# A change to a kernel

A Trainium2 kernel in Tile. Each change is traced through the code before it is run; then its result is given, and at the end why.

## The inputs

The reference program's inputs, by name, type and shape:

~~~text
x: float32 [3125, 256]
src: int32 [50000]
dst: int32 [50000]
edge_attr_64: float32 [50000, 64]
edge_weight: float32 [50000]
L0_gnn_W: float32 [256, 256]
L0_gnn_att_src: float32 [8, 32]
L0_gnn_att_dst: float32 [8, 32]
L0_gnn_bias: float32 [256]
L0_gnn_ln_w: float32 [256]
L0_gnn_ln_b: float32 [256]
L0_ffn_router_w: float32 [8, 256]
L0_ffn_w1: float32 [8, 256, 256]
L0_ffn_b1: float32 [8, 256]
L0_ffn_w2: float32 [8, 256, 256]
L0_ffn_b2: float32 [8, 256]
L1_gnn_W1: float32 [256, 576]
L1_gnn_b1: float32 [256]
L1_gnn_W2: float32 [256, 256]
L1_gnn_b2: float32 [256]
L1_gnn_W_ih: float32 [768, 256]
L1_gnn_b_ih: float32 [768]
L1_gnn_W_hh: float32 [768, 256]
L1_gnn_b_hh: float32 [768]
L1_ffn_router_w: float32 [32, 256]
L1_ffn_router_b: float32 [32]
L1_ffn_W1: float32 [32, 256, 64]
L1_ffn_b1: float32 [32, 64]
L1_ffn_W2: float32 [32, 64, 256]
L1_ffn_b2: float32 [32, 256]
L2_gnn_weight: float32 [256, 256]
L2_gnn_bias: float32 [256]
L2_ffn_Wr: float32 [256, 8]
L2_ffn_br: float32 [8]
L2_ffn_W1: float32 [8, 256, 256]
L2_ffn_b1: float32 [8, 256]
L2_ffn_g1: float32 [8, 256]
L2_ffn_be1: float32 [8, 256]
L2_ffn_m1: float32 [8, 256]
L2_ffn_v1: float32 [8, 256]
L2_ffn_W2: float32 [8, 256, 256]
L2_ffn_b2: float32 [8, 256]
L2_ffn_g2: float32 [8, 256]
L2_ffn_be2: float32 [8, 256]
L2_ffn_m2: float32 [8, 256]
L2_ffn_v2: float32 [8, 256]
L2_ffn_Wo: float32 [8, 256, 256]
L2_ffn_bo: float32 [8, 256]
L3_gnn_c1_w1: float32 [256, 256]
L3_gnn_c1_b1: float32 [256]
L3_gnn_c1_w2: float32 [256, 256]
L3_gnn_c1_b2: float32 [256]
L3_gnn_c1_g: float32 [256]
L3_gnn_c1_b: float32 [256]
L3_gnn_bn1_g: float32 [256]
L3_gnn_bn1_b: float32 [256]
L3_gnn_c2_w1: float32 [256, 256]
L3_gnn_c2_b1: float32 [256]
L3_gnn_c2_w2: float32 [256, 256]
L3_gnn_c2_b2: float32 [256]
L3_gnn_c2_g: float32 [256]
L3_gnn_c2_b: float32 [256]
L3_gnn_bn2_g: float32 [256]
L3_gnn_bn2_b: float32 [256]
L3_ffn_gate_w: float32 [256, 16]
L3_ffn_gate_b: float32 [16]
L3_ffn_w1: float32 [16, 256, 512]
L3_ffn_b1: float32 [16, 512]
L3_ffn_w2: float32 [16, 512, 256]
L3_ffn_b2: float32 [16, 256]
L3_ffn_gamma: float32 [256]
L3_ffn_beta: float32 [256]
~~~

## The kernel

This version passes the check below. Parts that the changes do not touch are left out, as marked.

~~~python
from contextlib import ExitStack, contextmanager, nullcontext
import concourse.bass as bass
import concourse.tile as tile
from concourse import bass_isa, mybir
from concourse._compat import with_exitstack
from concourse.masks import make_identity
F32 = mybir.dt.float32
BF16 = mybir.dt.bfloat16
I32 = mybir.dt.int32
U32 = mybir.dt.uint32
AF = mybir.ActivationFunctionType
OP = mybir.AluOpType
AX = mybir.AxisListType
PSUM = bass.MemoryType.PSUM
P = 128
N = 3125
D = 256
E = 50000
NT = 25
NR = NT * P
LAST = N - (NT - 1) * P
G = 8
NG = 49
NE = NG * G * P
ET = NG * G
K = 2
TR = NR + P
W = D + 8
HEADS = 8
BLOCKS = [(s, min(512, NR - s)) for s in range(0, NR, 512)]
# ... lines 31 to 33 left out
GF = 14
def tiles(k, n, T):
    return (k * N - n) // T + n
SLOTS = max(T * tiles(k, n, T) for k, n, T in ((2, 8, 256), (1, 32, 128), (2, 16, 256)))
# ... lines 38 to 40 left out
W_FIRST = [max(0, int(_edge(t, -1) // P)) for t in range(NT)]
W_LAST = [min(ET - 1, int(-(-_edge(t + 1, 1) // P)) - 1) for t in range(NT)]
W_LAST[NT - 1] = ET - 1
WIN = [[t for t in range(NT) if W_FIRST[t] <= i <= W_LAST[t]] for i in range(ET)]
BT = 18
# ... lines 46 to 51 left out
B_FULL = [int(_count(t, -1) // P) for t in range(NT)]
RUNS = []
for _i in range(ET):
    if RUNS and WIN[_i] == RUNS[-1][2]:
        RUNS[-1][1] = _i + 1
    else:
        RUNS.append([_i, _i + 1, WIN[_i]])
# ... lines 59 to 61 left out
def gnn_ffn_kernel(ctx: ExitStack, tc: tile.TileContext, I: dict, out: bass.AP):
    nc = tc.nc
    V, S, PE = nc.vector, nc.scalar, nc.tensor
# ... lines 65 to 74 stand in the diff
    iota32 = const.tile([P, 32], F32, name="iota32")
    nc.gpsimd.iota(iota32, pattern=[[1, 32]], base=0, channel_multiplier=0,
                   allow_small_or_imprecise_dtypes=True)
    ones1 = const.tile([1, P], F32, name="ones1")
    V.memset(ones1, 1.0)
    zero = const.tile([P, W], F32, name="zero")
    V.memset(zero, 0.0)
    x = const.tile([P, NT, D], F32, name="x")
# ... lines 83 to 96 stand in the diff
    nc.gpsimd.iota(iota256, pattern=[[1, 2 * P]], base=0, channel_multiplier=0,
                   allow_small_or_imprecise_dtypes=True)
    node_id = const.tile([P, NT], F32, name="node_id")
    nc.gpsimd.iota(node_id, pattern=[[P, NT]], base=0, channel_multiplier=1,
                   allow_small_or_imprecise_dtypes=True)
    iota1 = const.tile([P, P], F32, name="iota1")
    nc.gpsimd.iota(iota1, pattern=[[1, P]], base=1, channel_multiplier=0, allow_small_or_imprecise_dtypes=True)
    valid = const.tile([P, NT], F32, name="valid")
    V.tensor_scalar(valid, node_id, N - 0.5, None, op0=OP.is_lt)
    upper = const.tile([P, P], F32, name="upper")
    V.memset(upper, 1.0)
    nc.gpsimd.affine_select(out=upper, in_=upper, compare_op=OP.is_gt, fill=0.0, base=0,
# ... lines 109 to 116 stand in the diff
    sloc = const.tile([P, ET], F32, name="sloc")
# ... lines 118 to 123 stand in the diff
        V.tensor_tensor(dloc, colf["dst"], dloc, op=OP.subtract)
        V.tensor_tensor(wid, dloc, wid, op=OP.is_lt)
        V.scalar_tensor_tensor(wid, dloc, 0.0, wid, op0=OP.is_ge, op1=OP.mult)
        ok = p.tile([P, 1], F32, name="win_ok")
        V.tensor_reduce(ok, wid, AX.X, OP.min)
        col1 = p.tile([P, 1], F32, name="win_1")
        V.memset(col1, 1.0)
        pt = ps.tile([1, 1], F32, name="win_p")
        PE.matmul(pt, ok, col1, start=True, stop=True)
        okf = p.tile([1, 1], F32, name="win_f")
        V.tensor_scalar(okf, pt, P - 0.5, None, op0=OP.is_gt)
        V.tensor_scalar(stile, colf["src"], 1.0 / P, -(P - 1.0) / (2.0 * P), op0=OP.mult, op1=OP.add)
        V.tensor_scalar(stile, stile, 1.5 * 2.0 ** 23, 1.5 * 2.0 ** 23, op0=OP.add, op1=OP.subtract)
        nc.gpsimd.iota(wid, pattern=[[P, ET]], base=0, channel_multiplier=1, allow_small_or_imprecise_dtypes=True)
        V.tensor_scalar(wid, wid, E - 0.5, float(NT), op0=OP.is_ge, op1=OP.mult)
        V.tensor_tensor(stile, stile, wid, op=OP.max)
        V.scalar_tensor_tensor(sloc, stile, -float(P), colf["src"], op0=OP.mult, op1=OP.add)
        V.tensor_scalar(sloc, sloc, 1.0, None, op0=OP.add)
        rt = p.tile([P, NT + 1], F32, name="win_rt")
# ... lines 143 to 146 left out
        po, pc = (ps.tile([P, NT + 1], F32, name="win_p" + k) for k in "oc")
        PE.matmul(pc, ones, rt, start=True, stop=True)
        PE.matmul(po, upper, rt, start=True, stop=True)
        V.scalar_tensor_tensor(sadj, iota256[:, :NT + 1], float(BT * P), po, op0=OP.mult, op1=OP.add)
        V.tensor_scalar(sadj, sadj, -1.0, None, op0=OP.add)
        lo, hi = p.tile([1, NT], F32, name="win_lo"), p.tile([1, NT], F32, name="win_hi")
        for a, b in ((0, NT - 1), (NT - 1, NT)):
            V.tensor_scalar(hi[:, a:b], pc[0:1, a:b], B_TILES[a] * P + 0.5, None, op0=OP.is_lt)
            V.tensor_scalar(lo[:, a:b], pc[0:1, a:b], B_FULL[a] * P - 0.5, None, op0=OP.is_gt)
        V.tensor_tensor(lo, lo, hi, op=OP.mult)
        V.tensor_reduce(hi[:, 0:1], lo, AX.X, OP.min)
# ... lines 158 to 166 stand in the diff
            row = (b * BT + B_FULL[b]) * P
            nc.sync.dma_start(slot_r[row:row + n * P].rearrange("(k p) w -> p k w", p=P),
                              zero[:, :D + 1].unsqueeze(1).to_broadcast([P, n, D + 1]))
    def tables(name, width):
        tabs = [tc.dram_tile([TR, width], F32, name=f"{name}{i}") for i in range(K)]
        for t in tabs:
            nc.sync.dma_start(t.rearrange("(p a) w -> p a w", p=P),
                              zero[:, :width].unsqueeze(1).to_broadcast([P, TR // P, width]))
# ... lines 175 to 183 left out
        V.tensor_tensor(r, r, v, op=OP.mult)
        V.tensor_tensor(r, r, s, op=OP.add)
        V.tensor_scalar(o, r, 0.5, None, op0=OP.mult)
    def rsqrt(pool, o, v, eps, tag):
        t = pool.tile(list(v.shape), F32, name=tag + "_e")
        V.tensor_scalar(t, v, eps, None, op0=OP.add)
        root(pool, t, t, tag)
        V.reciprocal(o, t)
    def norm_tiles(p, src, dst, t0, n):
        st = p.tile([P, n, 6], F32, name="ln_st")
        mv = p.tile([P, n, 2], F32, name="ln_mv")
        rs = p.tile([P, n], F32, name="ln_rs")
        for t in range(n):
            V.bn_stats(st[:, t], src[:, t0 + t])
            V.bn_aggr(mv[:, t], st[:, t])
        rsqrt(p, rs, mv[:, :, 1], EPS, "ln")
        for t in range(n):
            V.tensor_scalar(dst[:, t0 + t], src[:, t0 + t], mv[:, t, 0:1], rs[:, t:t + 1],
                            op0=OP.subtract, op1=OP.mult)
    def layernorm(src, dst):
        with tc.tile_pool(name="ln", bufs=1) as p:
            norm_tiles(p, src, dst, 0, NT)
    def transpose_nodes(src, dst):
        with tc.tile_pool(name="tps", bufs=3, space=PSUM) as ps:
            for s, n in BLOCKS:
                for c in range(2):
                    pt = ps.tile([P, 512], F32, name="tp")
# ... lines 211 to 215 left out
    def transposed(src):
        nonlocal xnT
        with tc.tile_pool(name="xt", bufs=1) as p:
            xnT = p.tile([P, 2, NR], F32, name="xnT")
            transpose_nodes(src, xnT)
            yield
    def load_w(pool, name, rows=2, cols=D):
        t = pool.tile([P, rows, cols], F32, name="w_" + name)
        nc.scalar.dma_start(t, I[name].rearrange("(k p) c -> p k c", p=P))
        return t
    def load_t(pool, name):
        t = pool.tile(list(I[name].shape), F32, name="a_" + name)
# ... lines 228 to 230 left out
        t = pool.tile([P, n], F32, name="b_" + name)
        nc.scalar.dma_start(t, bc_rows(I[name], n))
        return t
# ... lines 234 to 239 stand in the diff
            for g in range(NG):
                gs = slice(g * G, (g + 1) * G)
                row = p.tile([P, G, P], I32, name="e_row")
                kr = I[key + "_row"]
                nc.sync.dma_start(row.rearrange("p t j -> p (t j)"),
# ... lines 245 to 284 left out
    def window_sums(width, messages, scaled, consume):
        with tc.tile_pool(name="wedge", bufs=2) as p, \
                tc.tile_pool(name="wedge_eq", bufs=6) as pe, \
                tc.tile_pool(name="wedge_acc", bufs=3, space=PSUM) as pacc, \
                tc.tile_pool(name="wedge_ps", bufs=3, space=PSUM) as ps:
# ... lines 290 to 309 left out
    def split3(pool, o, v):
        shape = list(v.shape)
        r = pool.tile(shape, F32, name="sp_r")
        V.tensor_copy(o[:, :, 0], v)
        V.tensor_tensor(r, v, o[:, :, 0], op=OP.subtract)
        V.tensor_copy(o[:, :, 1], r)
        V.tensor_tensor(r, r, o[:, :, 1], op=OP.subtract)
        V.tensor_copy(o[:, :, 2], r)
    def dst_hot(pool, g, bufs=None):
        row = pool.tile([P, GF * P], I32, name="w_row", bufs=1)
        kr = I["dst_row"]
        nc.sync.dma_start(row, bass.AP(tensor=kr.tensor, offset=kr.offset + g * GF * P,
                                       ap=[[0, P], [1, GF * P]]))
        hot = {}
# ... lines 324 to 326 left out
            hot[t] = pool.tile([P, GF * P], BF16, name=f"w_hot{k}", **({"bufs": bufs} if bufs else {}))
# ... lines 328 to 330 left out
    def from_dst(o, hot, i, parts, width, start=True):
# ... lines 332 to 336 left out
    def logits(pool, wname, n, bname=None):
# ... lines 338 to 340 left out
        per = min(NT, 512 // n)
        with tc.tile_pool(name="lg_ps", bufs=2, space=PSUM) as ps:
            for t0 in range(0, NT, per):
# ... lines 344 to 349 left out
                pv = pt[:, :m * n].rearrange("p (t e) -> p t e", e=n)
# ... lines 351 to 363 left out
        hot = []
# ... lines 365 to 371 left out
        hot, mx = best(pool, lg, n, 2)
# ... lines 373 to 376 left out
        V.tensor_scalar(w0, r, 1.0, None, op0=OP.add)
        V.reciprocal(w0, w0)
        V.tensor_tensor(r, r, w0, op=OP.mult)
        c, d = (pool.tile([P, NT, n], F32, name="t2" + k) for k in "cd")
        V.tensor_tensor(c, hot[0], w0.unsqueeze(2).to_broadcast([P, NT, n]), op=OP.mult)
        V.tensor_tensor(d, hot[1], r.unsqueeze(2).to_broadcast([P, NT, n]), op=OP.mult)
        V.tensor_tensor(c, c, d, op=OP.add)
        return hot, (w0, r), c
    def transpose_small(pool, src, n, name):
        dst = pool.tile([n, NR], F32, name=name)
        with tc.tile_pool(name="ts_ps", bufs=2, space=PSUM) as ps:
            for s, m in BLOCKS:
                pt = ps.tile([n, 512], F32, name="ts_p")
                for u in range(m // P):
# ... lines 391 to 404 stand in the diff
                tc.tile_pool(name="ex_py", bufs=3, space=PSUM) as ppy:
            for e in range(n):
                ws = []
                for i, (name, f, _) in enumerate(layers):
                    w = wp.tile([P, 2, f], F32, name=f"ex_w{i}")
# ... lines 410 to 412 left out
                wl = wp.tile([P, nf, D], F32, name="ex_wl")
# ... lines 414 to 436 left out
    def slots(pool, hot, n, T):
        m = tiles(len(hot), n, T)
        h = pool.tile([P, n, NT], F32, name="sl_h")
        hv = h.rearrange("p e t -> p t e")
        vb = valid.unsqueeze(2).to_broadcast([P, NT, n])
        if len(hot) == 1:
            V.tensor_tensor(hv, hot[0], vb, op=OP.mult)
        else:
            V.tensor_tensor(hv, hot[0], hot[1], op=OP.add)
            V.tensor_tensor(hv, hv, vb, op=OP.mult)
# ... lines 447 to 459 stand in the diff
        V.tensor_tensor_scan(end, zero[:, 0:1].to_broadcast([P, n]), cnt, 0.0, OP.add, OP.add)
        V.tensor_tensor(adj, adj, cum[:, :, NT - 1], op=OP.subtract)
# ... lines 462 to 474 stand in the diff
            V.tensor_tensor(h.rearrange("p e t -> p t e"), o, cum.rearrange("p e t -> p t e"), op=OP.mult)
            f = pool.tile([P, NT], F32, name=f"sl_f{k}")
            V.tensor_reduce(f, h.rearrange("p e t -> p t e"), AX.X, OP.add)
            V.scalar_tensor_tensor(f, f, node_id[:, 0:1], valid, op0=OP.subtract, op1=OP.mult)
# ... lines 479 to 485 stand in the diff
        groups.append(key)
        def put(idx, rows):
            d = nc.gpsimd.indirect_dma_start(out=table, in_=rows, in_offset=None,
                                             out_offset=bass.IndirectOffsetOnAxis(ap=idx, axis=0)).ins
            if len(names) == count - 1:
                for name in names[:-1]:
                    tc.add_manual_dep(d, name, mybir.DependencyInfo(mybir.DependencyClass.Sync,
                                                                    mybir.DependencyReason.DATA), reason="the last")
            elif names:
                tc.declare_no_dep(d, group=key, reason="rows of their own")
# ... lines 496 to 510 stand in the diff
                    tc.tile_pool(name="se_ph", bufs=4, space=PSUM) as pph, \
                    tc.tile_pool(name="se_py", bufs=2, space=PSUM) as ppy:
                last = None
                def load(i):
                    nonlocal last
                    with tc.issue_after(last.ins) if last else nullcontext():
                        e = nc.values_load(eid[0:1, i:i + 1], engines=[mybir.EngineType.SP],
# ... lines 518 to 524 stand in the diff
                        for u in range(nu):
# ... lines 526 to 535 stand in the diff
                    for j in range(nj):
                        ph = pph.tile([P, T], F32, name="se_ph")
                        for c in range(2):
                            PE.matmul(ph[:fp], w[:, c * f + j * P:c * f + j * P + fp], xT[:, c],
                                      start=c == 0, stop=c == 1)
                        S.activation(h[:fp, j], ph[:fp], act, bias=w[:fp, o1 + j:o1 + j + 1])
                    if i + 1 < m:
                        nxt = load(i + 1)
                    py = ppy.tile([P, nu, D], F32, name="se_py")
                    kp = P if f >= P else f + 1
                    for u in range(nu):
# ... lines 547 to 549 left out
                    y = hp.tile([P, nu, D], F32, name="se_y")
                    if f < P:
                        V.tensor_scalar(y, py, 0.0, None, op0=OP.max)
                    else:
# ... lines 554 to 566 stand in the diff
        exs = p.tile([P, NT, 8], F32, name="exs")
        w = load_w(p, "L0_gnn_W")
        with transposed(xn), tc.tile_pool(name="gat_ps", bufs=3, space=PSUM) as ps, \
                tc.tile_pool(name="gat_t", bufs=2) as tp:
            att = {k: load_bc(tp, "L0_gnn_" + k, D) for k in ("att_src", "att_dst")}
            for t in range(NT):
                pt = ps.tile([P, D], F32, name="gat_p")
                for c in range(2):
                    PE.matmul(pt, xnT[:, c, t * P:(t + 1) * P], w[:, c], start=c == 0, stop=c == 1)
                S.copy(hs[:, t, :D], pt)
            for t0 in range(0, NT, 5):
                ts = slice(t0, t0 + 5)
# ... lines 579 to 598 left out
    def gat():
# ... lines 600 to 602 left out
        with tc.tile_pool(name="gat", bufs=1) as p:
# ... lines 604 to 620 left out
            with tc.tile_pool(name="gat_o", bufs=2) as op_:
# ... lines 622 to 624 left out
                def normalise(t0, n, s):
                    ts = slice(t0, t0 + n)
# ... lines 627 to 643 left out
                for t0 in range(0, NT, 5):
                    ts = slice(t0, t0 + 5)
                    b3 = [P, 5, D]
# ... lines 647 to 649 left out
    def add_two(acc, w):
        def add(t, g):
            for k in range(2):
                V.scalar_tensor_tensor(acc[:, t], g[:, k], w[k][:, t:t + 1], acc[:, t], op0=OP.mult, op1=OP.add)
        return add
    def moe_gelu():
        layernorm(x, xn)
        with tc.tile_pool(name="m0", bufs=1) as p:
            with transposed(xn):
                lg = logits(p, "L0_ffn_router_wT", 8)
            hot, w, c = top2(p, lg, 8)
# ... lines 661 to 667 stand in the diff
        whh = load_w(p, "L1_gnn_W_hhT", 2, 3 * D)
        bih = load_t(p, "L1_gnn_b_ih_col")
        bhh = load_t(p, "L1_gnn_b_hh_col")
        bsum = p.tile([P, 6], F32, name="bsum")
        V.tensor_tensor(bsum, bih, bhh, op=OP.add)
# ... lines 673 to 728 left out
    def block_transposed(pool, ps, src, t0, nt, name):
        o = pool.tile([P, 2, 512], F32, name=name)
        for c in range(2):
            pt = ps.tile([P, 512], F32, name="bt_p")
            for u in range(nt):
                PE.transpose(pt[:, u * P:(u + 1) * P], src[:, t0 + u, c * P:(c + 1) * P], ident)
            S.copy(o[:, c, :nt * P], pt[:, :nt * P])
        return o
    class Router:
        def __init__(self, p, n, count, wname, bname=None, bias=None):
# ... lines 739 to 744 left out
        def block(self, sp, bp, ps, t0, nt, acc=None):
            n, ts = self.n, slice(t0, t0 + nt)
            norm_tiles(sp, x, xn, t0, nt)
            xT = block_transposed(bp, ps, xn, t0, nt, "ro_xT")
            pt = ps.tile([P, 512], F32, name="bt_p")
# ... lines 750 to 754 left out
            pv = pt[:, :nt * n].rearrange("p (t e) -> p t e", e=n)
# ... lines 756 to 766 left out
            b3 = [P, nt, n]
# ... lines 768 to 782 left out
            pt = ps.tile([P, 512], F32, name="bt_p")
# ... lines 784 to 786 left out
            S.copy(cT[:, :nt * P], pt[:n, :nt * P])
            for t in range(0, nt, 2):
                m = min(2, nt - t)
                pt = ps.tile([P, 512], F32, name="bt_p")
                for v in range(m):
                    PE.matmul(pt[:, v * D:(v + 1) * D], cT[:, (t + v) * P:(t + v + 1) * P], self.bias,
# ... lines 793 to 801 stand in the diff
                zero_slots()
                zero_buckets(slot_r)
                a_parts = p.tile([P, NT, 3, 16], BF16, name="gw_ap")
                with tc.tile_pool(name="gw_s", bufs=1) as tp:
                    split3(tp, a_parts, ad)
                with tc.tile_pool(name="gw_e", bufs=2) as ep, tc.tile_pool(name="gw_eq", bufs=6) as eqp, \
                        tc.tile_pool(name="gw_b", bufs=2) as bp, tc.tile_pool(name="gw_t", bufs=1) as sp, \
                        tc.tile_pool(name="gw_acc", bufs=3, space=PSUM) as pacc, \
                        tc.tile_pool(name="gw_pa", bufs=2, space=PSUM) as ppa, \
                        tc.tile_pool(name="gw_bt", bufs=3, space=PSUM) as pbt:
# ... lines 812 to 814 left out
                    acc = {}
                    def consume(t, s):
                        b3 = [P, HEADS, D // HEADS]
# ... lines 818 to 825 left out
                        if t % 4 == 3 or t == NT - 1:
                            t0 = t - t % 4
                            nt = t + 1 - t0
                            ts = slice(t0, t + 1)
                            norm_tiles(sp, xn, xn, t0, nt)
                            b3 = [P, nt, D]
# ... lines 832 to 836 left out
                    for g in range(ET // GF):
# ... lines 838 to 844 left out
                        pv = pa[:, :GF * 16].rearrange("p (u k) -> p u k", k=16)
# ... lines 846 to 857 left out
                        for u in range(GF):
# ... lines 859 to 862 left out
                            for k, t in enumerate(WIN[i]):
                                if i == W_FIRST[t]:
                                    acc[t] = pacc.tile([P, 512], F32, name="gw_acc")
                                    own = bp.tile([P, W], F32, name="gw_own")
                                    V.tensor_tensor(own[:, :D].rearrange("p (h c) -> p h c", h=HEADS),
# ... lines 868 to 870 left out
                                    V.tensor_copy(own[:, D:], exs[:, t])
                                    PE.matmul(acc[t][:, :W], ident, own, start=True, stop=False)
                                PE.matmul(acc[t][:, :W], eq[:, k * P:(k + 1) * P], m[:, u],
# ... lines 874 to 880 stand in the diff
        p_tab = tc.dram_tile([NR, D], F32, name="mp_p")
        q_tab = tc.dram_tile([NR, D], F32, name="mp_q")
        with transposed(xn), tc.tile_pool(name="mp", bufs=1) as p:
            w1 = {k: load_w(p, "L1_gnn_W1T_" + k) for k in "ab"}
            w1c = load_t(p, "L1_gnn_W1T_c")
            b1 = load_bc(p, "L1_gnn_b1", D)
            with tc.tile_pool(name="mp_ps", bufs=4, space=PSUM) as ps, tc.tile_pool(name="mp_t", bufs=3) as tp:
                for t0 in range(0, NT, 5):
                    o = {k: tp.tile([P, 5, D], F32, name="mp_o" + k) for k in "ab"}
# ... lines 890 to 921 left out
            with tc.tile_pool(name="gru", bufs=2) as q, \
                    tc.tile_pool(name="gru_ps", bufs=3, space=PSUM) as ps, \
                    tc.tile_pool(name="gru_pt", bufs=2, space=PSUM) as pst:
                for s, n in BLOCKS:
                    block(q, ps, pst, s, n, load_sums(q, tabs, W, s // P, n // P), xnT[:, :, s:s + n])
    def bucket_slots(p, pos):
        acc = p.tile([P, ET], F32, name="bk_pos")
        for b in range(NT + 1):
            eq, cum = (p.tile([P, ET], F32, name="bk_" + k, bufs=2) for k in ("eq", "cum"))
            V.tensor_scalar(eq, stile, float(b), None, op0=OP.is_equal)
            V.tensor_tensor_scan(cum, zero[:, 0:1].to_broadcast([P, ET]), eq, sadj[:, b:b + 1], OP.add, OP.add)
            V.tensor_tensor(cum if b else acc, cum, eq, op=OP.mult)
            if b:
                V.tensor_tensor(acc, acc, cum, op=OP.add)
# ... lines 936 to 961 stand in the diff
                    r = ep.tile([P, GF, D + 1], F32, name="mq_r", bufs=3)
                    V.tensor_copy(r[:, :, D], sloc[:, g * GF:(g + 1) * GF])
                    for u in range(0, GF, 2):
                        pt = ps.tile([P, 2, D], F32, name="mq_pe")
                        for v in range(2):
                            i = g * GF + u + v
                            PE.matmul(pt[:, v], ea[:, (u + v) * P:(u + v + 1) * P], w1c, start=True, stop=False)
                            from_dst(pt[:, v], hot, i, q_parts, D, start=False)
                        S.copy(r[:, u:u + 2, :D], pt)
# ... lines 971 to 973 left out
        with tc.tile_pool(name="mb", bufs=1) as p, tc.tile_pool(name="mb_e", bufs=2) as ep, \
                tc.tile_pool(name="mb_b", bufs=2) as bp, tc.tile_pool(name="mb_g", bufs=1) as gp, \
                tc.tile_pool(name="mb_acc", bufs=2, space=PSUM) as pacc, \
# ... lines 977 to 983 left out
            for s, n in BLOCKS:
# ... lines 985 to 991 left out
                for u in range(n // P):
# ... lines 993 to 1000 left out
                    acc = pacc.tile([P, 512], F32, name="mb_acc")
                    for k0 in range(0, B_TILES[b], GB):
                        m = min(GB, B_TILES[b] - k0)
                        r = ep.tile([P, GB, D + 1], F32, name="mb_r", bufs=3)
                        row = (b * BT + k0) * P
# ... lines 1006 to 1018 left out
                        for h0 in range(0, m, 2):
# ... lines 1020 to 1025 left out
                            S.activation(f[:, h0:h1, :D], f[:, h0:h1, :D], AF.Relu)
                        for k in range(m):
                            PE.matmul(acc[:, :W], eq[:, k], f[:, k], start=k0 + k == 0, stop=k0 + k == B_TILES[b] - 1)
                    S.copy(seg[:, u], acc[:, :W])
                block(gp, gps, gpt, s, n, seg, hT)
    def moe_top1():
        layernorm(x, xn)
        with tc.tile_pool(name="m1", bufs=1) as p:
# ... lines 1034 to 1041 stand in the diff
        V.tensor_tensor(sq, v, v, op=OP.mult)
        V.tensor_scalar(a, sq, 1 / 13, 1 / 11, op0=OP.mult, op1=OP.add)
        for k in (9, 7, 5, 3, 1):
            V.tensor_tensor(a, a, sq, op=OP.mult)
            V.tensor_scalar(a, a, 1 / k, None, op0=OP.add)
        V.tensor_tensor(a, a, v, op=OP.mult)
        V.tensor_scalar(b, v, -1.0, 1.0, op0=OP.mult, op1=OP.add)
        V.reciprocal(b, b)
        V.scalar_tensor_tensor(b, v, 1.0, b, op0=OP.add, op1=OP.mult)
        S.activation(b, b, AF.Ln)
        V.scalar_tensor_tensor(b, b, 0.5, a, op0=OP.mult, op1=OP.subtract)
        V.tensor_scalar(sq, v, 0.25, None, op0=OP.is_ge)
        V.tensor_tensor(b, b, sq, op=OP.mult)
        V.tensor_tensor(o, a, b, op=OP.add)
# ... lines 1056 to 1059 left out
    def hyper():
# ... lines 1061 to 1067 left out
        with tc.tile_pool(name="hy_x", bufs=1) as px:
# ... lines 1069 to 1112 left out
            with tc.tile_pool(name="hy", bufs=1) as p:
# ... lines 1114 to 1162 left out
                with transposed(u), tc.tile_pool(name="hy_ps", bufs=3, space=PSUM) as ps:
# ... lines 1164 to 1221 left out
        with transposed(xn), tc.tile_pool(name="m2", bufs=1) as p:
# ... lines 1223 to 1248 left out
    def hyper_bn(h_tab):
        layernorm(x, xn)
        x_tab = tc.dram_tile([NR, D + 1], F32, name="hy_x")
        with ExitStack() as st:
            def pool(name, bufs, space=None):
                return st.enter_context(tc.tile_pool(name=name, bufs=bufs, space=space) if space
# ... lines 1255 to 1630 left out
    def hconvs(windowed, h_tab1=None):
# ... lines 1632 to 1634 left out
        with tc.tile_pool(name="hc", bufs=1) as p:
            hT = p.tile([P, 2, NR], F32, name="hc_hT")
            def conv(c, inT):
# ... lines 1638 to 1642 left out
                if not ready:
# ... lines 1644 to 1646 left out
                    with ExitStack() as st:
# ... lines 1648 to 1650 left out
                        ps = st.enter_context(tc.tile_pool(name="hc_ps", bufs=4, space=PSUM))
# ... lines 1652 to 1674 left out
                with tc.tile_pool(name="hc_a", bufs=2) as q, \
                        tc.tile_pool(name="hc_pt", bufs=1 if windowed else 3, space=PSUM) as pst, \
                        tc.tile_pool(name="hc_pa", bufs=1 if windowed else 3, space=PSUM) as ps:
# ... lines 1678 to 1726 left out
            with tc.tile_pool(name="hc_f", bufs=3, space=PSUM) as ps, tc.tile_pool(name="hc_ft", bufs=2) as tp:
                for t in range(NT):
# ... lines 1729 to 1731 left out
                    r = tp.tile([P, D], F32, name="hc_fr")
                    V.tensor_tensor(r, xn[:, t], pt, op=OP.add)
                    V.scalar_tensor_tensor(x[:, t], r, 0.0, x[:, t], op0=OP.max, op1=OP.add)
    def moe_relu():
        layernorm(x, xn)
        with tc.tile_pool(name="m3", bufs=1) as p:
            gamma = load_bc(p, "L3_ffn_gamma", D)
            beta = load_bc(p, "L3_ffn_beta", D)
# ... lines 1740 to 1766 stand in the diff
        hconvs(True, h_tab)
        moe_relu()
# ... lines 1769 to 1774 stand in the diff
        mpnn()
        moe_top1()
        hyper()
# ... lines 1778 to 1785 stand in the diff
        return np.ascontiguousarray(a)
    i = {k: np.asarray(v) for k, v in inputs.items()}
    o = {"x": c(i["x"])}
    for k in ("src", "dst"):
        v = np.concatenate([i[k], np.full(NE - E, N, i[k].dtype)])
        o[k + "_row"] = v
        o[k + "_col"] = c(v.reshape(ET, P).T)
    v = np.concatenate([i["edge_weight"], np.zeros(NE - E, i["edge_weight"].dtype)])
    o["ew_col"] = c(v.reshape(ET, P).T)
# ... lines 1795 to 1809 left out
    def lanes(w1, b1, w2, b2=None):
        n, _, f = w1.shape
# ... lines 1812 to 1842 left out
~~~

## The check

Each version is built for the chip and then run in the instruction-level simulator with its race detector on. The run must end, and the outputs must be finite and agree with the reference within bounds. A version can fail by a data race, a semaphore race, a deadlock, NaN or inf, wrong values, a read of memory that it has not written, or a refusal by the build. The simulator fills memory that was never written with NaN and refuses most reads of bytes that still belong to an earlier tile. Tile gives a tile its slot at its first write; tiles of one tag take their slots in the order in which the code first writes them, while other ready work may be reordered; a deadlock over slots is found when the kernel is built.

## Change 1, to the kernel above

~~~diff
--- before.py
+++ after.py
@@ -65,10 +65,6 @@
     const = ctx.enter_context(tc.tile_pool(name="const", bufs=1))
     ident = const.tile([P, P], F32, name="ident")
     make_identity(nc, ident)
-    lower = const.tile([P, P], F32, name="lower")
-    V.memset(lower, 1.0)
-    nc.gpsimd.affine_select(out=lower, in_=lower, compare_op=OP.is_gt, fill=0.0, base=0,
-                            pattern=[[-1, P]], channel_multiplier=1)
     spare = const.tile([P, 1], F32, name="spare")
     nc.gpsimd.iota(spare, pattern=[[0, 1]], base=NR, channel_multiplier=1,
                    allow_small_or_imprecise_dtypes=True)
@@ -83,14 +79,13 @@
     V.memset(x[:, NT - 1], 0.0)
     nc.sync.dma_start(x[:, :NT - 1], I["x"][:(NT - 1) * P].rearrange("(t p) d -> p t d", p=P))
     nc.sync.dma_start(x[:LAST, NT - 1], I["x"][(NT - 1) * P:])
-    xn = const.tile([P, NT, D], F32, name="xn")
+    xw = const.tile([P, NT, D + 1], F32, name="xn")
+    xn = xw[:, :, :D]
     xnT = None
     col, colf, lead = {}, {}, {}
     for k in ("src", "dst"):
         col[k] = const.tile([P, ET], I32, name=k + "_col")
         nc.scalar.dma_start(col[k], I[k + "_col"])
-        colf[k] = const.tile([P, ET], F32, name=k + "_colf")
-        V.tensor_copy(colf[k], col[k])
     ew = const.tile([P, ET], F32, name="ew")
     nc.scalar.dma_start(ew, I["ew_col"])
     iota256 = const.tile([P, 2 * P], F32, name="iota256")
@@ -109,8 +104,8 @@
                             pattern=[[1, P]], channel_multiplier=-1)
     ones = const.tile([P, P], F32, name="ones")
     V.memset(ones, 1.0)
-    slot_x = tc.dram_tile([SLOTS + P, D], F32, name="slot_x")
-    slot_y = tc.dram_tile([SLOTS + P, D], F32, name="slot_y")
+    slot_x = tc.dram_tile([SLOTS + P, D + 1], F32, name="slot_x")
+    rows_y = tc.dram_tile([2 * NR + SLOTS, D], F32, name="rows_y")
     dloc = const.tile([P, ET], F32, name="dloc")
     flag = const.tile([1, 1], I32, name="flag")
     stile = const.tile([P, ET], F32, name="stile")
@@ -118,6 +113,9 @@
     sadj = const.tile([P, NT + 1], F32, name="sadj")
     with tc.tile_pool(name="win", bufs=1) as p, tc.tile_pool(name="win_ps", bufs=1, space=PSUM) as ps:
         wid = p.tile([P, ET], F32, name="win_w")
+        for k in ("src", "dst"):
+            colf[k] = p.tile([P, ET], F32, name=k + "_colw")
+            V.tensor_copy(colf[k], col[k])
         for a, b, ts in RUNS:
             nc.gpsimd.memset(dloc[:, a:b], float(ts[0] * P))
             nc.gpsimd.memset(wid[:, a:b], float(len(ts) * P))
@@ -158,9 +156,10 @@
         V.tensor_tensor(okf, okf, hi[:, 0:1], op=OP.mult)
         V.tensor_copy(flag, okf)
     def zero_slots():
-        for tab, n in ((slot_x, SLOTS + P), (slot_y, P)):
-            nc.sync.dma_start(tab[:n].rearrange("(a p) w -> p a w", p=P),
-                              zero[:, :D].unsqueeze(1).to_broadcast([P, n // P, D]))
+        nc.sync.dma_start(slot_x.rearrange("(a p) w -> p a w", p=P),
+                          zero[:, :D + 1].unsqueeze(1).to_broadcast([P, SLOTS // P + 1, D + 1]))
+        for k in range(2):
+            nc.sync.dma_start(rows_y[k * NR + N:(k + 1) * NR], zero[:NR - N, :D])
     def zero_buckets(slot_r):
         for b in range(NT):
             n = B_TILES[b] - B_FULL[b]
@@ -234,6 +233,7 @@
     def gather(dst, table, idx):
         nc.gpsimd.indirect_dma_start(out=dst, out_offset=None, in_=table,
                                      in_offset=bass.IndirectOffsetOnAxis(ap=idx, axis=0))
+    lower = None
     def edge_sums(key, tabs, width, messages, scaled, first):
         with tc.tile_pool(name="edge", bufs=2) as p, \
                 tc.tile_pool(name="edge_ps", bufs=6, space=PSUM) as ps:
@@ -391,14 +391,15 @@
                     PE.transpose(pt[:, u * P:(u + 1) * P], src[:, s // P + u], ident)
                 V.tensor_copy(dst[:, s:s + m], pt[:, :m])
         return dst
-    def add_expert_bias(pool, c, n, bname, acc):
+    def add_expert_bias(pool, c, n, bname, acc, o=None):
+        o = acc if o is None else o
         cT = transpose_small(pool, c, n, "cT")
         b = load_t(pool, bname)
         with tc.tile_pool(name="eb_ps", bufs=2, space=PSUM) as ps:
             for t in range(NT):
                 pt = ps.tile([P, D], F32, name="eb_p")
                 PE.matmul(pt, cT[:, t * P:(t + 1) * P], b, start=True, stop=True)
-                V.tensor_tensor(acc[:, t], acc[:, t], pt, op=OP.add)
+                V.tensor_tensor(o[:, t], acc[:, t], pt, op=OP.add)
     def experts(pool, n, layers, last, c, acc):
         with tc.tile_pool(name="ex_w", bufs=2) as wp, tc.tile_pool(name="ex_h", bufs=2) as hp, \
                 tc.tile_pool(name="ex_ph", bufs=4, space=PSUM) as pph, \
@@ -447,13 +448,14 @@
         cum = pool.tile([P, n, NT], F32, name="sl_c")
         V.tensor_tensor_scan(cum.rearrange("p e t -> p (e t)"), zero[:, 0:1].to_broadcast([P, n * NT]),
                              h.rearrange("p e t -> p (e t)"), 0.0, OP.add, OP.add)
-        rt, adj, cnt = (pool.tile([P, n], F32, name="sl_" + k) for k in ("rt", "adj", "cnt"))
+        rt, adj, cnt, total = (pool.tile([P, n], F32, name="sl_" + k) for k in ("rt", "adj", "cnt", "tot"))
         V.tensor_reduce(rt, h, AX.X, OP.add)
         with tc.tile_pool(name="sl_ps", bufs=1, space=PSUM) as ps:
             po, pc = ps.tile([P, n], F32, name="sl_po"), ps.tile([P, n], F32, name="sl_pc")
             PE.matmul(pc, ones, rt, start=True, stop=True)
             PE.matmul(po, upper, rt, start=True, stop=True)
-            V.tensor_scalar(cnt, pc, 1.0 / T, (T - 1) / (2.0 * T), op0=OP.mult, op1=OP.add)
+            V.tensor_copy(total, pc)
+            V.tensor_scalar(cnt, total, 1.0 / T, (T - 1) / (2.0 * T), op0=OP.mult, op1=OP.add)
             V.tensor_scalar(cnt, cnt, 2.0 ** 23, 2.0 ** 23, op0=OP.add, op1=OP.subtract)
             V.tensor_tensor(adj, po, rt, op=OP.add)
         end = pool.tile([P, n], F32, name="sl_e")
@@ -462,13 +464,13 @@
         V.tensor_tensor(cnt, end, cnt, op=OP.subtract)
         V.scalar_tensor_tensor(adj, cnt, float(T), adj, op0=OP.mult, op1=OP.add)
         V.tensor_scalar(adj, adj, P - 1.0, None, op0=OP.add)
-        le = pool.tile([1, m, n], F32, name="sl_le")
-        V.tensor_tensor(le, end[0:1].unsqueeze(1).to_broadcast([1, m, n]),
-                        iota256[0:1, :m].unsqueeze(2).to_broadcast([1, m, n]), op=OP.is_le)
-        ef = pool.tile([1, m], F32, name="sl_ef")
+        le = pool.tile([P, m, n], F32, name="sl_le")
+        V.tensor_tensor(le, cnt.unsqueeze(1).to_broadcast([P, m, n]),
+                        iota256[:, :m].unsqueeze(2).to_broadcast([P, m, n]), op=OP.is_le)
+        ef = pool.tile([P, m], F32, name="sl_ef")
         V.tensor_reduce(ef, le, AX.X, OP.add)
         eid = pool.tile([1, m], I32, name="sl_eid")
-        V.tensor_scalar(eid, ef, n - 1.0, None, op0=OP.min)
+        V.tensor_scalar(eid, ef[0:1], -1.0, None, op0=OP.add)
         V.tensor_tensor(cum, cum, adj.unsqueeze(2).to_broadcast([P, n, NT]), op=OP.add)
         pos = []
         for k, o in enumerate(hot):
@@ -479,7 +481,19 @@
             i = pool.tile([P, NT], I32, name=f"sl_i{k}")
             V.tensor_scalar(i, f, node_id[:, 0:1], None, op0=OP.add)
             pos.append(i)
-        return pos, eid
+        V.scalar_tensor_tensor(adj, cnt, float(T), total, op0=OP.mult, op1=OP.add)
+        V.tensor_copy(end[:, 0:1], adj[:, 0:1])
+        V.tensor_tensor(end[:, 1:], adj[:, 1:], adj[:, :n - 1], op=OP.subtract)
+        V.tensor_tensor(le, le, end.unsqueeze(1).to_broadcast([P, m, n]), op=OP.mult)
+        V.tensor_reduce(ef, le, AX.X, OP.add)
+        V.scalar_tensor_tensor(ef, iota256[:, :m], -float(T), ef, op0=OP.mult, op1=OP.add)
+        lim = pool.tile([P, m, T // P], F32, name="sl_lim")
+        own = pool.tile([P, m], F32, name="sl_own")
+        V.tensor_scalar(own, iota256[:, :m], float(T), node_id[:, 0:1], op0=OP.mult, op1=OP.add)
+        for u in range(T // P):
+            V.tensor_scalar(lim[:, :, u], ef, -float(u * P), node_id[:, 0:1], op0=OP.add, op1=OP.is_le)
+            V.scalar_tensor_tensor(lim[:, :, u], own, float(2 * NR + u * P), lim[:, :, u], op0=OP.add, op1=OP.mult)
+        return pos, eid, lim
     groups = []
     def scatter(table, count):
         names, key = [], f"scatter{len(groups)}"
@@ -496,15 +510,21 @@
             tc.add_to_no_dep_group(key, d)
             names.append(d.name)
         return put
-    def sparse_experts(hot, n, T, name, f, act, add, beside=iter(())):
+    def sparse_experts(hot, n, T, name, f, act, beside=iter(()), meanwhile=None):
         m, nu, nj, fp = tiles(len(hot), n, T), T // P, -(-f // P), min(f, P)
         o1, o2 = 2 * f, 2 * f + nj
         with tc.tile_pool(name="se", bufs=1) as p:
-            pos, eid = slots(p, hot, n, T)
+            V.tensor_copy(xw[:, :, D], node_id)
+            pos, eid, lim = slots(p, hot, n, T)
             put = scatter(slot_x[:P + m * T], len(hot) * NT)
             for k in range(len(hot)):
                 for t in range(NT):
-                    put(pos[k][:, t:t + 1], xn[:, t])
+                    if k:
+                        V.tensor_scalar(xw[:, t, D:], xw[:, t, D:], float(NR), None, op0=OP.add)
+                    put(pos[k][:, t:t + 1], xw[:, t])
+            back = scatter(rows_y, m * nu)
+            if meanwhile:
+                meanwhile()
             with tc.tile_pool(name="se_w", bufs=4) as wp, tc.tile_pool(name="se_x", bufs=3) as xp, \
                     tc.tile_pool(name="se_h", bufs=3) as hp, \
                     tc.tile_pool(name="se_pt", bufs=2, space=PSUM) as ppt, \
@@ -518,7 +538,7 @@
                                            min_val=0, max_val=n - 1)
                     w = wp.tile([P, o2 + nj * D], F32, name="se_w")
                     last = nc.sync.dma_start(w, I[name][bass.ds(e * P, P)])
-                    r = xp.tile([P, nu, D], F32, name="se_r")
+                    r = xp.tile([P, nu, D + 1], F32, name="se_r")
                     nc.sync.dma_start(r, slot_x[P + i * T:P + (i + 1) * T].rearrange("(u p) d -> p u d", p=P))
                     pt = ppt.tile([P, 2, T], F32, name="se_pt")
                     for c in range(2):
@@ -526,10 +546,12 @@
                             PE.transpose(pt[:, c, u * P:(u + 1) * P], r[:, u, c * P:(c + 1) * P], ident)
                     xT = xp.tile([P, 2, T], F32, name="se_xT")
                     V.tensor_copy(xT, pt)
-                    return w, xT
+                    to = xp.tile([P, nu], I32, name="se_to")
+                    V.tensor_tensor(to, r[:, :, D], lim[:, i], op=OP.max)
+                    return w, xT, to
                 nxt = load(0)
                 for i in range(m):
-                    w, xT = nxt
+                    w, xT, to = nxt
                     h = hp.tile([P, nj, T], F32, name="se_h")
                     if f < P:
                         V.memset(h[f:f + 1], 1.0)
@@ -554,13 +576,21 @@
                         out_y = V.tensor_copy(y, py)
                         with tc.issue_after(out_y.ins):
                             next(beside, None)
-                    nc.gpsimd.dma_start(slot_y[P + i * T:P + (i + 1) * T].rearrange("(u p) d -> p u d", p=P), y)
-            with tc.tile_pool(name="se_g", bufs=6) as gp:
-                for t in range(NT):
-                    g = gp.tile([P, len(hot), D], F32, name="se_g")
-                    for k in range(len(hot)):
-                        gather(g[:, k], slot_y[:P + m * T], pos[k][:, t:t + 1])
-                    add(t, g)
+                    for u in range(nu):
+                        back(to[:, u:u + 1], y[:, u])
+        def collect(pool, t0, nt):
+            g = pool.tile([P, len(hot), 4, D], F32, name="se_g")[:, :, :nt]
+            for k in range(len(hot)):
+                row = k * NR + t0 * P
+                nc.sync.dma_start(g[:, k], rows_y[row:row + nt * P].rearrange("(t p) d -> p t d", p=P))
+            return g
+        return collect
+    def gathered(collect, add):
+        with tc.tile_pool(name="se_g", bufs=3) as gp:
+            for s, n in BLOCKS:
+                g = collect(gp, s // P, n // P)
+                for u in range(n // P):
+                    add(s // P + u, g[:, :, u])
     def attention(p, h_tab):
         hs = p.tile([P, NT, W], F32, name="hs")
         ad = p.tile([P, NT, 16], F32, name="ad")
@@ -661,7 +691,7 @@
             for t0 in range(0, NT, 5):
                 V.tensor_tensor(x[:, t0:t0 + 5], x[:, t0:t0 + 5], xn[:, t0:t0 + 5], op=OP.add)
             add_expert_bias(p, c, 8, "L0_ffn_b2", x)
-            sparse_experts(hot, 8, 256, "L0_ffn_lanes", 256, AF.Gelu, add_two(x, w))
+            gathered(sparse_experts(hot, 8, 256, "L0_ffn_lanes", 256, AF.Gelu), add_two(x, w))
     def gru(p):
         w2 = load_w(p, "L1_gnn_W2T")
         wih = load_w(p, "L1_gnn_W_ihT", 2, 3 * D)
@@ -793,9 +823,9 @@
                               start=True, stop=True)
                 V.tensor_tensor(acc[:, t0 + t:t0 + t + m], acc[:, t0 + t:t0 + t + m],
                                 pt[:, :m * D].rearrange("p (t d) -> p t d", d=D), op=OP.add)
-    def gat_gelu(slot_r, beside):
+    def gat_gelu(mp, slot_r, beside):
         h_tab = tc.dram_tile([NR, W], F32, name="gat_h")
-        with tc.tile_pool(name="m0", bufs=1) as mp:
+        if True:
             router = Router(mp, 8, 2, "L0_ffn_router_wT", bias="L0_ffn_b2")
             with tc.tile_pool(name="gw", bufs=1) as p:
                 hs, ad, exs = attention(p, h_tab)
@@ -874,7 +904,7 @@
                                           start=False, stop=i == W_LAST[t])
                                 if i == W_LAST[t]:
                                     consume(t, acc.pop(t)[:, :W])
-            sparse_experts(router.hot, 8, 256, "L0_ffn_lanes", 256, AF.Gelu, add_two(x, router.w), beside)
+            return sparse_experts(router.hot, 8, 256, "L0_ffn_lanes", 256, AF.Gelu, beside), router.w
     def mpnn():
         layernorm(x, xn)
         tabs = tables("mp", W)
@@ -936,26 +966,41 @@
             if b == NT:
                 V.tensor_copy(pos, acc)
             yield
-    def mpnn_buckets(pos, slot_r):
-        layernorm(x, xn)
-        with tc.tile_pool(name="mq", bufs=1) as p:
+    def mpnn_buckets(pos, slot_r, collect, weights):
+        with tc.tile_pool(name="mq", bufs=1) as p, tc.tile_pool(name="mq_t", bufs=1) as tp, \
+                tc.tile_pool(name="mq_ps", bufs=2, space=PSUM) as pbt:
             q_parts = p.tile([P, NT, 3, D], BF16, name="mq_q")
             w1c = load_t(p, "L1_gnn_W1T_c")
-            with transposed(xn), tc.tile_pool(name="mq_w", bufs=1) as wp, \
-                    tc.tile_pool(name="mq_ps", bufs=4, space=PSUM) as ps, tc.tile_pool(name="mq_t", bufs=2) as tp:
-                w1b = load_w(wp, "L1_gnn_W1T_b")
-                for t0 in range(0, NT, 5):
-                    o = tp.tile([P, 5, D], F32, name="mq_o")
-                    for t in range(5):
-                        pt = ps.tile([P, D], F32, name="mq_pt")
+            w1b = load_w(p, "L1_gnn_W1T_b")
+            add = add_two(x, weights)
+            def prepare(s, n):
+                t0, nt = s // P, n // P
+                g = collect(tp, t0, nt)
+                for u in range(nt):
+                    add(t0 + u, g[:, :, u])
+                norm_tiles(tp, x, xn, t0, nt)
+                xT = block_transposed(tp, pbt, xn, t0, nt, "mq_xT")
+                for t in range(0, nt, 2):
+                    m = min(2, nt - t)
+                    pt = pbt.tile([P, 512], F32, name="bt_p")
+                    for v in range(m):
                         for c in range(2):
-                            PE.matmul(pt, xnT[:, c, (t0 + t) * P:(t0 + t + 1) * P], w1b[:, c],
+                            PE.matmul(pt[:, v * D:(v + 1) * D], xT[:, c, (t + v) * P:(t + v + 1) * P], w1b[:, c],
                                       start=c == 0, stop=c == 1)
-                        S.copy(o[:, t], pt)
-                    split3(tp, q_parts[:, t0:t0 + 5], o)
+                    pv = pt[:, :m * D].rearrange("p (t d) -> p t d", d=D)
+                    o = q_parts[:, t0 + t:t0 + t + m]
+                    r = tp.tile([P, 2, D], F32, name="mq_r3")[:, :m]
+                    S.copy(o[:, :, 0], pv)
+                    V.tensor_tensor(r, pv, o[:, :, 0], op=OP.subtract)
+                    S.copy(o[:, :, 1], r)
+                    V.tensor_tensor(o[:, :, 2], r, o[:, :, 1], op=OP.subtract)
+            blocks = list(BLOCKS)
             put = scatter(slot_r, ET)
             with tc.tile_pool(name="mq_e", bufs=2) as ep, tc.tile_pool(name="mq_p", bufs=4, space=PSUM) as ps:
                 for g in range(ET // GF):
+                    ahead = WIN[min((g + 2) * GF, ET) - 1][-1]
+                    while blocks and blocks[0][0] <= ahead * P:
+                        prepare(*blocks.pop(0))
                     ea = ep.tile([64, GF * P], F32, name="mq_ea")
                     nc.sync.dma_start(ea, I["edge_attrT"][:, g * GF * P:(g + 1) * GF * P])
                     hot = dst_hot(ep, g)
@@ -1034,8 +1079,8 @@
             with transposed(xn):
                 lg = logits(p, "L1_ffn_router_wT", 32, "L1_ffn_router_b")
             hot, _ = best(p, lg, 32, 1)
-            sparse_experts(hot, 32, 128, "L1_ffn_lanes", 64, AF.Relu,
-                           lambda t, g: V.tensor_tensor(x[:, t], x[:, t], g[:, 0], op=OP.add))
+            gathered(sparse_experts(hot, 32, 128, "L1_ffn_lanes", 64, AF.Relu),
+                     lambda t, g: V.tensor_tensor(x[:, t], x[:, t], g[:, 0], op=OP.add))
     def artanh(pool, o, v, tag):
         shape = list(v.shape)
         sq, a, b = (pool.tile(shape, F32, name=f"{tag}_{k}") for k in ("sq", "a", "b"))
@@ -1740,27 +1785,42 @@
             with transposed(xn):
                 lg = logits(p, "L3_ffn_gate_w", 16, "L3_ffn_gate_b")
             hot, w, c = top2(p, lg, 16)
-            def add(t, g):
-                if t == 0:
-                    add_expert_bias(p, c, 16, "L3_ffn_b2", xn)
-                add_two(xn, w)(t, g)
-            sparse_experts(hot, 16, 256, "L3_ffn_lanes", 512, AF.Relu, add)
-            layernorm(xn, xn)
-            for t0 in range(0, NT, 5):
-                ts = slice(t0, t0 + 5)
-                b3 = [P, 5, D]
-                V.tensor_tensor(xn[:, ts], xn[:, ts], gamma.unsqueeze(1).to_broadcast(b3), op=OP.mult)
-                V.tensor_tensor(x[:, ts], x[:, ts], beta.unsqueeze(1).to_broadcast(b3), op=OP.add)
-                V.tensor_tensor(x[:, ts], x[:, ts], xn[:, ts], op=OP.add)
+            def later():
+                for t0 in range(0, NT, 5):
+                    ts = slice(t0, t0 + 5)
+                    V.tensor_tensor(x[:, ts], x[:, ts], beta.unsqueeze(1).to_broadcast([P, 5, D]), op=OP.add)
+                    yield
+            side, y = later(), p.tile([P, NT, D], F32, name="m3_y")
+            collect = sparse_experts(hot, 16, 256, "L3_ffn_lanes", 512, AF.Relu, side,
+                                     lambda: add_expert_bias(p, c, 16, "L3_ffn_b2", xn, y))
+            for _ in side:
+                pass
+            add = add_two(y, w)
+            with tc.tile_pool(name="se_g", bufs=3) as gp, tc.tile_pool(name="m3_s", bufs=2) as sp:
+                for s0, n in BLOCKS:
+                    t0, nt = s0 // P, n // P
+                    ts = slice(t0, t0 + nt)
+                    g = collect(gp, t0, nt)
+                    for u in range(nt):
+                        add(t0 + u, g[:, :, u])
+                    norm_tiles(sp, y, xn, t0, nt)
+                    V.tensor_tensor(xn[:, ts], xn[:, ts], gamma.unsqueeze(1).to_broadcast([P, nt, D]), op=OP.mult)
+                    V.tensor_tensor(x[:, ts], x[:, ts], xn[:, ts], op=OP.add)
+                    for a, b in ((t0, min(t0 + nt, NT - 1)),):
+                        if a < b:
+                            nc.sync.dma_start(out[a * P:b * P].rearrange("(t p) d -> p t d", p=P), x[:, a:b])
+                    if t0 + nt == NT:
+                        nc.sync.dma_start(out[(NT - 1) * P:], x[:LAST, NT - 1])
     layernorm(x, xn)
     in_windows = nc.values_load(flag[0:1, 0:1], min_val=0, max_val=1)
     with tc.If(in_windows == 1) as branch:
         slot_r = tc.dram_tile([B_ROWS + 2 * P, D + 1], F32, name="slot_r")
         with tc.tile_pool(name="bk", bufs=1) as p:
             pos = p.tile([P, ET], I32, name="bk_i")
-            with tc.tile_pool(name="bk_t", bufs=1) as tp:
-                gat_gelu(slot_r, bucket_slots(tp, pos))
-            mpnn_buckets(pos, slot_r)
+            with tc.tile_pool(name="m0", bufs=1) as mp:
+                with tc.tile_pool(name="bk_t", bufs=1) as tp:
+                    collect, weights = gat_gelu(mp, slot_r, bucket_slots(tp, pos))
+                mpnn_buckets(pos, slot_r, collect, weights)
         moe_top1()
         h_tab = tc.dram_tile([NR, D], F32, name="hc_tabc1")
         hyper_bn(h_tab)
@@ -1769,6 +1829,12 @@
     with branch.Else(), tc.tile_pool(name="lead", bufs=1) as p:
         for k in ("src", "dst"):
             lead[k] = p.tile([P, ET], I32, name=k + "_lead")
+            colf[k] = p.tile([P, ET], F32, name=k + "_colf")
+            V.tensor_copy(colf[k], col[k])
+        lower = p.tile([P, P], F32, name="lower")
+        V.memset(lower, 1.0)
+        nc.gpsimd.affine_select(out=lower, in_=lower, compare_op=OP.is_gt, fill=0.0, base=0,
+                                pattern=[[-1, P]], channel_multiplier=1)
         zero_slots()
         gat()
         moe_gelu()
@@ -1778,8 +1844,6 @@
         moe_bn()
         hconvs(False)
         moe_relu()
-    nc.sync.dma_start(out[:(NT - 1) * P].rearrange("(t p) d -> p t d", p=P), x[:, :NT - 1])
-    nc.sync.dma_start(out[(NT - 1) * P:], x[:LAST, NT - 1])
 def layout(inputs):
     import numpy as np
     def c(a):
~~~

### Trace

1. Hunks in order.
- `lower` and `colf` leave `const`; `colf` is rebuilt in `win` and in the Else pool.
- `xn` becomes a view of `xw` [P, 25, 257]; column 256 carries a row id.
- `slot_x` widens to 257; `slot_y` becomes `rows_y` [2·NR + SLOTS, 256]; `zero_slots` changes.
- `lower = None` at kernel level; `add_expert_bias` gains an output `o`.
- `slots`: `le` and `ef` move to 128 partitions, `eid` comes from `cnt`, and `total`, `lim`, `own` are new.
- `sparse_experts`: scatters `xw`, computes `to`, scatters `y` through `back`, returns `collect`.
- `gat_gelu` takes pool `mp`; `mpnn_buckets` gains `prepare` and opens pools `mq_t` and `mq_ps` beside `mq`.
- `moe_relu` gains `y`, `later`, per-block output DMAs; the final DMAs go.

2. Sizes. tiles(2,8,256) = 6242//256+8 = 32; tiles(1,32,128) = 3093//128+32 = 56; tiles(2,16,256) = 6234//256+16 = 40. SLOTS = max(8192, 7168, 10240) = 10240. NR = 3200, so `rows_y` has 16640 rows. `zero_slots` writes 81 row tiles of 257 columns from `zero` [P, 264]; 81·128 = 10368 = SLOTS + P. It zeroes rows 3125..3199 and 6325..6399 from `zero[:75]`. All in range.

3. `colf` and `lower`. The printed readers of `colf` sit inside `win`; `bucket_slots` uses `stile`, `sadj` from `const`. Else assigns `colf` and `lower` before `gat()`, and the closures resolve the kernel's variable. Readers in the omitted If-branch lines are not printed.

4. Expert ids. After `V.tensor_tensor(cnt, end, cnt, subtract)`, `cnt` holds each expert's first tile. `le[i,e]` = start_e ≤ i, `ef` counts them, `eid = ef - 1`. With tile counts 4, 0, 3 the starts are 0, 4, 4: tile 3 gives expert 0, tile 4 gives count 3, expert 2. start_0 = 0 keeps the id ≥ 0 and the count ≤ n keeps it ≤ n−1.

5. `lim`. `adj` = start·T + total is rewritten after its last read in `cum + adj`. `end` becomes differences; the masked sum telescopes to adj[eid]; subtracting i·T leaves the rows filled from tile i on. With total 700, start 0, T 256: tile 0 gives 700, tile 2 gives 188. For u = 0, (188 ≤ p) marks partitions 188 and up, so none; for u = 1, 60 ≤ p marks slots 188..255 as empty. Empty slots get 2·NR + i·T + u·P + p, unique, at most 6400 + 10239 = 16639. Trailing tiles give a value ≤ 0 and are wholly empty.

6. `to = max(r[:, :, D], lim[:, i])`. A filled slot has lim 0 and takes its id. An empty slot holds 0 or an id from an earlier call, below 6400, so the spare row wins. `r` [P, nu, 257] is fully loaded and `slot_x` was fully zeroed, so no NaN enters. The output is int32 in SBUF from fp32 inputs below 2^24, the same form as `sl_i`. Indices are unique within each DMA, as the Trainium skill (DMA: Bandwidth & Descriptors) requires of an indirect scatter.

7. Id column. `V.tensor_copy(xw[:, :, D], node_id)` precedes the puts. For k = 1, t = 0, the VectorE add of NR overwrites `xw[:, 0, 256]`, which put (0,0) reads, and put (1,0) reads the new value. Does the no-dep group remove that order? `declare_no_dep(d, group=key)` is applied to the DMA `d` against the group's DMAs; the add is not a member, so its tile dependencies stay. Padding nodes: `f` is multiplied by `valid`, so they land on rows 53..127 of `slot_x`, below the loads at `P + i*T`. Put (0,24) and put (1,24) both write those rows; (1,24) is the last of 50 and carries manual deps on `names[:-1]` and no declared exemption.

8. `back`. Count m·nu: 64, 56, 80 calls, equal to the loop's m × nu calls, so the last branch fires. The last DMA depends on all earlier ones, and `collect` reads `rows_y` after it. Every valid node writes row k·NR + id once; padding rows keep the zeros of step 2 and are never scattered to. For top-1 only k = 0 is read. Is a second call's scatter ordered after the first call's `collect` reads? Its first DMA has empty `names` and keeps its dependencies; later ones drop only those toward their own group. Their data also descends from `x`, which consumed every `collect` read.

9. `collect` tile [P, k, 4, 256] sliced to nt; BLOCKS gives six blocks of 4 tiles and a last of 1 (3072, 128). Only written slices are read: `g[:, :, u]` for u < nt.

10. `prepare` schedule. ET//GF = 28 groups. `from_dst` in group g needs `q_parts` for WIN of edges up to (g+1)·14−1; `ahead` looks to (g+2)·14−1, and blocks with start ≤ ahead·128 are prepared. At g = 26, index 391 has last window 24 since W_LAST[24] = ET−1; 3072 ≤ 3072 pops the last block. All blocks of `x` and `xn` are done before the `mb` section.

11. PSUM in `mq`. `mq_ps` has one tag `bt_p`, 2 banks; `mq_p` has `mq_pe` [P,2,256] fp32, 4 banks; 6 of 8 unless `dst_hot` adds more in omitted lines. The `with` line's indentation matches the old `mq` pool, and `mb` opens at that level afterwards. Two groups share a `bt_p` bank: v = 0 finishes both matmuls before v = 1 starts. The Trainium skill (PSUM — Partial Sum Buffer) says the start flag clears bits, not data, so columns 0..255 survive. `pv` covers only m·D columns. Each VectorE op has at most one PSUM input. ScalarE and VectorE reads of the bank are serialized by Tile's bank tracker. With `tp` at bufs 1, `se_g`, `mq_xT` and `mq_r3` are each consumed before the next write.

12. Three-way split. hi = bf16(pv), r = pv − hi, mid = bf16(r), lo = bf16(r − mid): the same values as `split3`.

13. SBUF per partition in `mq`. `x` 25600, `xw` 25700, `q_parts` 38400, `mq_t` about 8192 + 4096 + 2048, `w1b` 2048, `mq_r` 3·14392 = 43176, `mq_ea` 14336, `w_row` 7168, hot tiles 7168 per tag. That is about 185–195 KB with two or three hot tags, plus the small `const` tiles of roughly 12 KB and `m0`, whose Router tiles are not printed. The usable limit is about 208 KiB = 212992 bytes. The total is close and cannot be formed; the 3.6 KB freed from `const` helps. In `mb`, `m0` now stays open too. In `moe_relu`, `y` adds 25600 beside `se_w` 4·8208, `se_h` 3·5–6 KB and `le` 2560, well under.

14. `moe_relu` values. `meanwhile` writes y = xn + bias for all 25 tiles with 2 PSUM banks, closed before the 8 banks of the expert pools open. `later` adds beta in five steps; f = 512 reaches `next(beside, None)`, and the drain loop finishes any rest. `norm_tiles(sp, y, xn)` rewrites `xn` after the puts read it. Output DMAs cover tiles 0..23 by block; the last block has a = b = 24 and only the 53-row DMA runs. Both branches end in `moe_relu`.

15. Weighing. No printed line gives a certain fault. The possible ones are SBUF space in `mq`/`mb` (a build refusal, met first) and the ordering around the no-dep groups. The riskiest new access is `back(to[:, u:u + 1], y[:, u])`, closed by the `OP.max` against `lim` and the last DMA's manual dependencies. The version is expected to pass.

Verdict before the run: it passes the check (chance of passing: 66 in 100).

### Result

The version passed the check. It also gave the right result on a Trainium2 chip.

## Why change 1 passed

A near version failed with a data race:

~~~text
RaceCondition: Single-core race (core 0)
WRITE(rows_y_98) without proper synchronization with prior op WRITE(rows_y_98) that updates DMASW0_49 to 7184, but this WRITE only waited on DMASW0_49 >= 7168. Both are SDMA packets (numbered per (queue, engine) ring, over the whole run, in the order their producers registered them): prior is packets on SWDGE queue 0 (qPoolDynamic) engines 0,1,2,3,4,5,6,7,8,9,10,11,12,13,14,15 (#448 on engine 0); current is packets on SWDGE queue 0 (qPoolDynamic) engines 0,1,2,3,4,5,6,7,8,9,10,11,12,13,14,15 (#449 on engine 0): the two DMAs spray these bytes over their engines differently (or the simulator doe [cut]
[cut]
~~~

From that version to this one (the hunks that bear on the fault; 2 others are left out):

~~~diff
--- before.py
+++ after.py
@@ -106,5 +106,5 @@
     V.memset(ones, 1.0)
     slot_x = tc.dram_tile([SLOTS + P, D + 1], F32, name="slot_x")
-    rows_y = tc.dram_tile([2 * NR + P, D], F32, name="rows_y")
+    rows_y = tc.dram_tile([2 * NR + SLOTS, D], F32, name="rows_y")
     dloc = const.tile([P, ET], F32, name="dloc")
     flag = const.tile([1, 1], I32, name="flag")
@@ -489,7 +489,9 @@
         V.scalar_tensor_tensor(ef, iota256[:, :m], -float(T), ef, op0=OP.mult, op1=OP.add)
         lim = pool.tile([P, m, T // P], F32, name="sl_lim")
+        own = pool.tile([P, m], F32, name="sl_own")
+        V.tensor_scalar(own, iota256[:, :m], float(T), node_id[:, 0:1], op0=OP.mult, op1=OP.add)
         for u in range(T // P):
-            V.tensor_scalar(lim[:, :, u], ef, -float(u * P), node_id[:, 0:1], op0=OP.add, op1=OP.is_gt)
-            V.tensor_scalar(lim[:, :, u], lim[:, :, u], 2.0 ** 20, node_id[:, 0:1], op0=OP.mult, op1=OP.add)
+            V.tensor_scalar(lim[:, :, u], ef, -float(u * P), node_id[:, 0:1], op0=OP.add, op1=OP.is_le)
+            V.scalar_tensor_tensor(lim[:, :, u], own, float(2 * NR + u * P), lim[:, :, u], op0=OP.add, op1=OP.mult)
         return pos, eid, lim
     groups = []
@@ -513,5 +515,5 @@
         o1, o2 = 2 * f, 2 * f + nj
         with tc.tile_pool(name="se", bufs=1) as p:
-            V.tensor_scalar(xw[:, :, D], node_id, float(P), None, op0=OP.add)
+            V.tensor_copy(xw[:, :, D], node_id)
             pos, eid, lim = slots(p, hot, n, T)
             put = scatter(slot_x[:P + m * T], len(hot) * NT)
@@ -546,5 +548,5 @@
                     V.tensor_copy(xT, pt)
                     to = xp.tile([P, nu], I32, name="se_to")
-                    V.tensor_tensor(to, r[:, :, D], lim[:, i], op=OP.min)
+                    V.tensor_tensor(to, r[:, :, D], lim[:, i], op=OP.max)
                     return w, xT, to
                 nxt = load(0)
~~~

The riskiest place is `back(to[:, u:u + 1], y[:, u])`. Inside `scatter`, `tc.declare_no_dep(d, group=key, reason="rows of their own")` removes the order between these DMAs. The rule comes from the code: the rows must be disjoint across all DMAs of the group but the last, which depends on all earlier ones.

Filled slots carry their id, `node_id` plus `k * NR`, below 6400. For empty slots, `lim` holds `2 * NR + u * P` plus `own` (i·T + p), one row per slot, at most 6400 + 10239 = 16639 in a table of 16640 rows. `OP.max` picks that row over a zero or a stale id.

In the near version `lim` was p for an empty slot and `2.0 ** 20` + p for a filled one. `OP.min` sent every empty slot to a row below 128: row 0 where the column still held zero, else row p. Different `back` DMAs thus wrote the same rows of `rows_y`. The message reports a write to `rows_y_98` unordered with a prior write, waiting for 7168 where the prior reaches 7184, one DMA's 16 later; both are SWDGE writes, packets #448 and #449 on engine 0, and `back` is the only printed GpSimd writer of `rows_y`. The Trainium skill (DMA: Bandwidth & Descriptors) states that one queue does not order two DMAs. The id column was offset by `P` in that version, so no filled slot named those rows; its `collect` lines are not printed, and no chip run of it is shown.

The trace in hindsight. Steps 5 and 6 decided it: a unique spare row per empty slot, chosen by `OP.max`.

Step 7 holds for the top-2 calls: `names[:-1]` includes (0,24) and leaves out only (1,23). In `moe_top1` there are 25 puts; put (0,24) is the last and the only one that writes the padding rows. Step 8 holds at "depends on all earlier ones", by two means: manual edges reach 62 of the 63 earlier DMAs for count 64; the previous one rests on the kept default dependency. Step 13's "`se_h` 3·5–6 KB" is 3·(4096 + 2048) = 18432 bytes, the top of that range. Its "roughly 12 KB" for the small `const` tiles is low: the printed ones sum to about 14.5 KB.

Steps 3, 11 and 13 rested on left-out lines; the result settles SBUF and PSUM space and the `colf` readers.

To carry over. When indirect scatters into one table are declared free of mutual dependencies, compute the destination row of the empty slots too, and check that no two DMAs of the group that stay unordered name the same row, even a row that nothing reads.
